# Relational layer schedule: layer-2 pair sums evacuated on the Vector engine, second row products moved into mid-slot, pair sums started one strip earlier

A Trainium2 kernel in raw Bass, reviewed for correctness before it was run.

## The reference

~~~python
import numpy as np
import jax
import jax.numpy as jnp
def _softmax(x, axis=-1):
    return jax.nn.softmax(x, axis=axis)
def _gelu(x):
    return jax.nn.gelu(x, approximate=True)
def _silu(x):
    return jax.nn.silu(x)
def _sigmoid(x):
    return jax.nn.sigmoid(x)
def _layernorm(x, axis=-1, eps=1e-05):
    m = jnp.mean(x, axis=axis, keepdims=True)
    v = jnp.var(x, axis=axis, keepdims=True)
    return (x - m) / jnp.sqrt(v + eps)
def _scatter_add(tgt, idx, src, axis=0):
    return tgt.at[idx].add(src)
def _segment_sum(src, seg, n):
    return jax.ops.segment_sum(src, seg, n)
kernel_name = 'mk_gnn_resnorm_d2_gnn_r32_d59480'
def setup_inputs(seed: int=0):
    np.random.seed(seed)
    _w = jnp.asarray
    def _rec_inputs():
        import jax
        import jax.numpy as jnp
        _gk = jax.random.key(seed)
        x = -0.000202 + 1 * jax.random.normal(jax.random.fold_in(_gk, 1), (3125, 128), jnp.float32)
        src = jax.random.randint(jax.random.fold_in(_gk, 2), (100000,), 0, 3125, jnp.int32)
        dst = jax.random.randint(jax.random.fold_in(_gk, 3), (100000,), 0, 3125, jnp.int32)
        _o = jnp.argsort(dst, stable=True)
        src = src[_o]
        dst = dst[_o]
        edge_type_8 = jax.random.randint(jax.random.fold_in(_gk, 12), (100000,), 0, 8, jnp.int32)
        return (x, src, dst, edge_type_8)
    x, src, dst, edge_type_8 = _rec_inputs()
    def _L0_gnn_setup():
        import jax, jax.numpy as jnp
        import numpy as np
        N = 50000
        E = 25000
        DIN, DH, DOUT, DCTX = (128, 128, 128, 64)
        def gcn_conv(x, src, dst, W, b):
            n = x.shape[0]
            h = x @ W
            loop = jnp.arange(n, dtype=src.dtype)
            s = jnp.concatenate([src, loop])
            d = jnp.concatenate([dst, loop])
            deg = jax.ops.segment_sum(jnp.ones(s.shape, h.dtype), d, num_segments=n)
            dinv = jax.lax.rsqrt(jnp.maximum(deg, 1.0))
            norm = dinv[s] * dinv[d]
            msgs = h[s] * norm[:, None]
            return jax.ops.segment_sum(msgs, d, num_segments=n) + b
        key = jax.random.key(seed)
        ks = jax.random.split(key, 8)
        x = jax.random.normal(ks[0], (N, DIN), jnp.float32)
        edge_index = jax.random.randint(ks[1], (2, E), 0, N, dtype=jnp.int64)
        ctx = jax.random.normal(ks[2], (1, DCTX), jnp.float32)
        init = lambda k, shp, fan: jax.random.normal(k, shp, jnp.float32) / np.sqrt(fan).astype(np.float32)
        W1 = init(ks[3], (DIN, DH), DIN)
        b1 = jnp.zeros((DH,), jnp.float32)
        W2 = init(ks[4], (DH, DOUT), DH)
        b2 = jnp.zeros((DOUT,), jnp.float32)
        Wg = init(ks[5], (DCTX, DOUT), DCTX)
        bg = jnp.zeros((DOUT,), jnp.float32)
        Wb = init(ks[6], (DCTX, DOUT), DCTX)
        return {'x': x, 'ctx': ctx, 'W1': W1, 'b1': b1, 'W2': W2, 'b2': b2, 'Wg': Wg, 'bg': bg, 'Wb': Wb, 'edge_index': edge_index}
    _L0_gnn_all = _L0_gnn_setup()
    _L0_gnn_in = {k: v for k, v in _L0_gnn_all.items() if k in ('ctx', 'W1', 'b1', 'W2', 'b2', 'Wg', 'bg', 'Wb')}
    del _L0_gnn_all
    def _L1_gnn_setup():
        import jax, jax.numpy as jnp
        import numpy as np
        N_ENT = 3125
        def _rgcn_layer(x, W, SW, b, src, dst, rel):
            xt = jnp.einsum('nd,rde->rne', x, W)
            msg = xt[rel, src]
            agg = jax.ops.segment_sum(msg, dst, num_segments=x.shape[0])
            return jax.nn.relu(agg + x @ SW + b)
        key = jax.random.key(seed)
        ks = jax.random.split(key, 8)
        d, R, E = (128, 8, 18750)
        scale = 1.0 / np.sqrt(d)
        return {'entity_emb': jax.random.normal(ks[0], (N_ENT, d), dtype=jnp.float32), 'w1': jax.random.normal(ks[1], (R, d, d), dtype=jnp.float32) * scale, 'sl1': jax.random.normal(ks[2], (d, d), dtype=jnp.float32) * scale, 'b1': jnp.zeros((d,), dtype=jnp.float32), 'w2': jax.random.normal(ks[3], (R, d, d), dtype=jnp.float32) * scale, 'sl2': jax.random.normal(ks[4], (d, d), dtype=jnp.float32) * scale, 'b2': jnp.zeros((d,), dtype=jnp.float32), 'edge_index': jax.random.randint(ks[5], (2, E), 0, N_ENT, dtype=jnp.int64), 'edge_type': jax.random.randint(ks[6], (E,), 0, R, dtype=jnp.int64)}
    _L1_gnn_all = _L1_gnn_setup()
    _L1_gnn_in = {k: v for k, v in _L1_gnn_all.items() if k in ('w1', 'sl1', 'b1', 'w2', 'sl2', 'b2')}
    del _L1_gnn_all
    return {'x': x, 'src': src, 'dst': dst, 'edge_type_8': edge_type_8, 'L0_gnn_ctx': _L0_gnn_in['ctx'], 'L0_gnn_W1': _L0_gnn_in['W1'], 'L0_gnn_b1': _L0_gnn_in['b1'], 'L0_gnn_W2': _L0_gnn_in['W2'], 'L0_gnn_b2': _L0_gnn_in['b2'], 'L0_gnn_Wg': _L0_gnn_in['Wg'], 'L0_gnn_bg': _L0_gnn_in['bg'], 'L0_gnn_Wb': _L0_gnn_in['Wb'], 'L1_gnn_w1': _L1_gnn_in['w1'], 'L1_gnn_sl1': _L1_gnn_in['sl1'], 'L1_gnn_b1': _L1_gnn_in['b1'], 'L1_gnn_w2': _L1_gnn_in['w2'], 'L1_gnn_sl2': _L1_gnn_in['sl2'], 'L1_gnn_b2': _L1_gnn_in['b2']}
def reference(x, src, dst, edge_type_8, L0_gnn_ctx, L0_gnn_W1, L0_gnn_b1, L0_gnn_W2, L0_gnn_b2, L0_gnn_Wg, L0_gnn_bg, L0_gnn_Wb, L1_gnn_w1, L1_gnn_sl1, L1_gnn_b1, L1_gnn_w2, L1_gnn_sl2, L1_gnn_b2):
    import jax
    import jax.numpy as jnp
    def _L0_gnn_ref(x, ctx, W1, b1, W2, b2, Wg, bg, Wb, edge_index):
        import jax, jax.numpy as jnp
        import numpy as np
        N = 50000
        E = 25000
        DIN, DH, DOUT, DCTX = (128, 128, 128, 64)
        def gcn_conv(x, src, dst, W, b):
            n = x.shape[0]
            h = x @ W
            loop = jnp.arange(n, dtype=src.dtype)
            s = jnp.concatenate([src, loop])
            d = jnp.concatenate([dst, loop])
            deg = jax.ops.segment_sum(jnp.ones(s.shape, h.dtype), d, num_segments=n)
            dinv = jax.lax.rsqrt(jnp.maximum(deg, 1.0))
            norm = dinv[s] * dinv[d]
            msgs = h[s] * norm[:, None]
            return jax.ops.segment_sum(msgs, d, num_segments=n) + b
        src, dst = (edge_index[0], edge_index[1])
        gate = jax.nn.sigmoid(ctx @ Wg + bg)
        bias = ctx @ Wb
        h = jax.nn.leaky_relu(gcn_conv(x, src, dst, W1, b1), negative_slope=0.2)
        out = gcn_conv(h, src, dst, W2, b2)
        return out * gate + bias
    def _L1_gnn_ref(entity_emb, w1, sl1, b1, w2, sl2, b2, edge_index, edge_type):
        import jax, jax.numpy as jnp
        import numpy as np
        N_ENT = 3125
        def _rgcn_layer(x, W, SW, b, src, dst, rel):
            xt = jnp.einsum('nd,rde->rne', x, W)
            msg = xt[rel, src]
            agg = jax.ops.segment_sum(msg, dst, num_segments=x.shape[0])
            return jax.nn.relu(agg + x @ SW + b)
        src, dst = (edge_index[0], edge_index[1])
        x = _rgcn_layer(entity_emb, w1, sl1, b1, src, dst, edge_type)
        x = _rgcn_layer(x, w2, sl2, b2, src, dst, edge_type)
        return x
    edge_index = jnp.stack([src, dst])
    x = _layernorm(x + _L0_gnn_ref(x, L0_gnn_ctx, L0_gnn_W1, L0_gnn_b1, L0_gnn_W2, L0_gnn_b2, L0_gnn_Wg, L0_gnn_bg, L0_gnn_Wb, edge_index), axis=-1)
    x = _layernorm(x + _L1_gnn_ref(x, L1_gnn_w1, L1_gnn_sl1, L1_gnn_b1, L1_gnn_w2, L1_gnn_sl2, L1_gnn_b2, edge_index, edge_type_8), axis=-1)
    return x
_drawn_inputs = setup_inputs
def setup_inputs(seed=0):
    import zlib
    import numpy as np
    out = dict(_drawn_inputs(seed))
    spreads = {'L0_gnn_b1': (0.0, 0.287),
     'L0_gnn_b2': (0.0, 0.1),
     'L0_gnn_bg': (0.0, 0.8),
     'L1_gnn_b1': (0.0, 0.708),
     'L1_gnn_b2': (0.0, 2.0)}
    factors = {'L0_gnn_W1': 8.0, 'L0_gnn_Wg': 3.507}
    for name, (base, spread) in spreads.items():
        noise = np.random.default_rng([zlib.crc32(name.encode()), seed]).standard_normal(out[name].shape)
        drawn = base * np.exp(spread * noise) if base else spread * noise
        out[name] = jnp.asarray(drawn.astype(out[name].dtype))
    for name, factor in factors.items():
        out[name] = (out[name] * factor).astype(out[name].dtype)
    return out
~~~

## The kernel before

This version passed the check below.

Parts that the change does not touch are left out, as marked.

~~~python
import concourse.bass as bass
from concourse import mybir
from contextlib import ExitStack
N_NODES, D, R, CTX = 3125, 128, 8, 64
E = 100000
P = 128
TILES = -(-N_NODES // P)
NP = TILES * P
LAST = N_NODES - (TILES - 1) * P
BATCH = 1024
CH = BATCH // P
NB = -(-E // BATCH)
TAIL = E - (NB - 1) * BATCH
FULL = 96
CHUNKS = -(-E // P)
W = 64
PASSES = NP // W
NO_NODE = 8191
LN_EPS = 1e-5
SLOPE = 0.2
BANK = 512
NBLK = -(-NP // BANK)
PARTS = 3
EARLY_SUMS = 4
BLOCK_ORDER = ((1, 2, 3, 4, NBLK - 1, NBLK - 2, 0), (0, NBLK - 2, *range(1, NBLK - 2), NBLK - 1))
BLOCK_BUFFER = ((1, 0, 1, 0, 0, 1, 0), (0, 1, 0, 1, 0, 1, 0))
FEATURES_AFTER = {4: (0, 1), 5: (2, 3, 4), 6: (5,)}
EDGES_AFTER = {4: (0, 1, 2), 5: (3, 4, 5), 6: (6, 7)}
PAIR = 2
GROUPS = -(-NP // (PAIR * P))
STRIPS = GROUPS * P
GKEYS = PAIR * TILES
CELLS = CH * GKEYS
UNITS = NP // (PAIR * CH)
UNIT_BLOCK = BANK // (PAIR * CH)
PAIRS = UNITS // 2
GROUP_PAIRS = P // (2 * CH)
HOT_RING = 2
PREP_SETS = ((0,), (1, 2), (3, 4, 5, 6), (7, 8, 9, 10, 11, 12))
FIRST_COLS = -(-CHUNKS // P)
EARLY = len(PREP_SETS[0]) * P
HALF = 32
HCOLS = HALF * R
RSTRIP = 2 * PAIR
HSTRIPS = HALF // RSTRIP
RKEYS = R * TILES
RCELLS = PAIR * RKEYS
USED, MADE = 36, 48
LAST_BLOCK = 256
RGROUPS = -(-MADE * HALF // (PAIR * P))
RSTRIPS = RGROUPS * P
PER_CHUNK = 4
BACK, WIN = 32, 64
GATHERS, ONEHOTS, HOTS, RINGS = 6, 4, 3, 4
AHEAD = 2
QUAD = 4 * HALF
STAGES3 = 4
STAGES = 8
TBANKS = 6
FAST_STAGES, FAST_BANKS = 6, 4
WIN_BANK = 6
DST, ROW, SRC, EDGE_ARRAYS = range(4)
EDGE_COLS = NB * CH
STAY = (MADE // 2 - 1, USED // 2 - 1)
# ... lines 65 to 100 left out
class Made:
    def __init__(self, slots):
        pairs, others = USED // 2, MADE - USED
        self.buffer, self.number, self.made, self.tenant, begin = [0, 1], [0, 1], [2], [None, None], []
        for w in range(pairs):
            begin.append(HSTRIPS * len(self.number))
            own, held = 2 * ((w + 1) % 2), w - 1 if w else None
            places = [own, own + 1]
            last = w + 1 == pairs
            for n in range(others - 2, others) if last else range((others - 2) * w // (pairs - 1), (others - 2) * (w + 1) // (pairs - 1)):
                self.buffer.append(own + n % 2 if last else own)
                self.number.append(USED + n)
                self.tenant.append(held)
                places = [own + 1, own]
            if w + 1 < pairs:
                for place in places:
                    self.tenant.append(held if place not in self.buffer[begin[w] // HSTRIPS:] else None)
                    self.buffer.append(place)
                    self.number.append(2 * (w + 1) + place % 2)
                self.made.append(len(self.number))
        assert len(self.number) == MADE and sorted(self.number) == list(range(MADE))
        n, gap = TILES * PARTS, 2
        begin.append(max(HSTRIPS * MADE, begin[-1] + 2 * HSTRIPS))
        self.pieces = [[] for _ in range(begin[-1])]
        for w in range(pairs):
            own = begin[w + 1] - begin[w] - gap
            for i in range(own):
                self.pieces[begin[w] + gap + i].append((w, n * i // own, n * (i + 1) // own))
        cost = [max(5, 2 + sum(b - a for _, a, b in p)) for p in self.pieces]
        until = [sum(cost[:k]) for k in range(len(cost) + 1)]
        steps, slots = len(self.pieces), slots - 1
        cuts = [0] + [next(k for k in range(steps + 1) if until[k] * slots >= until[steps] * min(s + 1, slots)) for s in range(1, slots + 1)]
        self.steps = [range(a, b) for a, b in zip(cuts, cuts[1:])] + [range(0)]
        self.quad_slot = [next(s for s, r in enumerate(self.steps) if begin[2 * i + 2] - 1 in r) for i in range(USED // 4)]
    def stores(self, j):
        return self.buffer[:j].count(self.buffer[j])
def spread_sums(slots):
    n, pairs, sums = TILES * PARTS, MADE // 2, []
    for s in range(slots):
        a, b = (n + n * (pairs - 1) * min(t, slots - 3) // (slots - 3) for t in (s, s + 1))
# ... lines 141 to 143 left out
def tile_order(gathers, quad_slots):
# ... lines 145 to 148 left out
    for s in range(gathers.slots):
        if waiting and waiting[0][0] <= s:
            at[s] = waiting.pop(0)[1]
    return at, [t for _, t in waiting]
# ... lines 153 to 165 left out
def gnn_kernel(nc, x, src, dst, rel, ctx_in, W1, b1, W2, b2, Wg, bg, Wb, w1, sl1, rb1, w2, sl2, rb2, out):
    f32, i32, f16, bf16 = mybir.dt.float32, mybir.dt.int32, mybir.dt.float16, mybir.dt.bfloat16
    ALU, ACT, AX = mybir.AluOpType, mybir.ActivationFunctionType, mybir.AxisListType
    table_gcn = nc.dram_tensor("table_gcn", (NP, D), f32).ap()
    tables_rel = [nc.dram_tensor(f"table_rel{n}", (NP * R, D), f32).ap() for n in range(2)]
    rcounts_dram = nc.dram_tensor("rcounts", (MADE, P, TILES * HCOLS), f16).ap()
    counts_dram = [nc.dram_tensor(f"counts{b}", (P, TILES, block_width(b)), f16).ap() for b in range(NBLK)]
    with ExitStack() as stack:
        def sb(name, shape, dt=f32):
            return stack.enter_context(nc.sbuf_tensor(name, shape, dt))
        def sem(name):
            return stack.enter_context(nc.semaphore(name))
# ... lines 178 to 231 left out
        HALF_COLS = TILES * HCOLS
        hot_mem = sb("hot_mem", [P, HALF_COLS], f16)
        PAIR_COLS = 2 * CH * P
# ... lines 235 to 270 left out
        ps = stack.enter_context(nc.psum_tensor("ps", [P, 8, BANK], f32))
# ... lines 272 to 320 left out
        XG = -(-TILES // 4)
        EDGE_LOADS, W_LOADS = 9, 14
        CTX_BANK, DEG_BANK, KEY_BANK, COUNT_BANK, FAULT_BANK = 4, 4, 6, 7, 5
        TURN_BANK, SPREAD_BANK, FEAT_BANK = 4, 5, 6
        SUM_BANK, QUAD_BANK, ROW_BANK, GATHER_BANK = 4, 5, 6, 7
# ... lines 326 to 343 left out
        RESIDENT = (*range(EARLY_SUMS + 2), NBLK, NBLK + 1)
# ... lines 345 to 373 left out
        LOOP_BATCHES = NB * PASSES
        WINDOWS = 4
# ... lines 376 to 382 left out
        TAIL_BANKS = (2, 3, ROW_BANK, 1)
        LEAD_IN, LEAD_ON = 12, 18
# ... lines 385 to 406 left out
        STARTS_AT, KEYS_AT, RELS_AT, FAULTS_AT, FLAG_AT = {1: 0, 2: 2, 3: 8}, {1: 4, 2: 14, 3: 22}, 25, 23, 24
        KEYS_TURNED, RELS_TURNED = {1: 5, 2: 15, 3: 23}, 26
        GATE_AT, ROOTS_AT, TURN_AT = 20, 23, 27
        LOW_AT = TURN_AT + 7
# ... lines 411 to 419 left out
        def key_events_at(h):
# ... lines 421 to 423 left out
                    when = RELS_TURNED
                else:
                    n = next(i for i, groups in enumerate(PREP_SETS) if g in groups)
                    when = KEYS_TURNED[n] + PREP_SETS[n].index(g) // (2 if n == 3 else 1) if n else 0
                if h == when:
                    at.append(e)
            return at
        assert KEYS_TURNED[3] + len(PREP_SETS[3]) // 2 <= RELS_TURNED < TURN_AT and FLAG_AT < TURN_AT
        def strip_pair(k):
            return made.number[k // HSTRIPS] * (HALF // PAIR) + 2 * (k % HSTRIPS)
        def halves_done(s):
            return [j for j in range(MADE) if HSTRIPS * j + HSTRIPS - 1 in made.steps[s]]
        def sums_done(pieces):
            return [w for w, _, end in pieces if end == TILES * PARTS]
        def blocks_done(layer, s):
            return [q for q, end in enumerate(gathers[layer].end_slot) if end == s]
        def ends_batch(layer, q):
            s = gathers[layer].end_slot[q]
            i = max(i for i, entry in enumerate(gathers[layer].in_slot[s]) if entry[3] == q)
            return (s, i) in gathers[layer].batch_end.values()
        def quads_done(layer, s):
            return [i for i, end in enumerate(made.quad_slot if layer == 2 else quads3) if end == s]
        def quad_tile(layer, i):
            return i if layer == 2 else QUAD_ORDER3[i]
        def row_stored(r, h):
            return stored3[(2 * r + h) % STAGES3], 16 * ((2 * r + h) // STAGES3)
        def parts_of(tiles):
            return [parts[:, c, tiles[0]:tiles[-1] + 1, :].rearrange("p t f -> p (t f)") for c in range(PARTS)]
        def split_block(n):
            return n % XG if n < XG else BLOCK_ORDER[n // XG - 1][n % XG]
# ... lines 454 to 473 left out
        def _(sp):
# ... lines 475 to 513 left out
            def store_rows(r):
                for h in range(2):
                    sp.wait_ge(row_second if h else row_first, r + 1)
                    sp.dma_start(table_rows(1, row_order[r], h), stage3[:, (2 * r + h) % STAGES3, :])\
                        .then_inc(stored3[(2 * r + h) % STAGES3], 16)
            def load_pair(p):
                sp.wait_ge(half_summed, PAIRS2 + p - 1)
                for h in range(2):
                    r = 2 * (p % 2) + h
                    sp.dma_start(halves[r], rcounts_dram[2 * PAIR_ORDER3[p] + h, :, :]).then_inc(halves_loaded[r], 16)
            def relational():
                for s in range(slots2):
                    if s - 1 in tile_at:
                        store_rows(row_number[tile_at[s - 1]])
                    for j in halves_done(s):
                        if made.number[j] // 2 in STAY:
                            continue
                        sp.wait_ge(rstrip_copied, HSTRIPS * (j + 1))
                        sp.dma_start(rcounts_dram[made.number[j], :, :], halves[made.buffer[j]]).then_inc(halves_stored[made.buffer[j]], 16)
                sp.wait_ge(half_summed, PAIRS2)
                for r in range(RINGS):
                    sp.wait_ge(halves_stored[r], 16 * (made.buffer.count(r) - 1))
                for t in tiles_left:
                    store_rows(row_number[t])
                at = 0
                for s in range(slots3 + 2):
# ... lines 540 to 543 left out
                    for f in finals_of(s - 2):
                        store_final(f)
                sp.wait_ge(out_stored, 16 * sum(1 + (TILES - 1 in e[3] and len(e[3]) > 1) for e in finals))
            def store_final(f):
                tiles = finals[f][3]
# ... lines 549 to 583 left out
        def _(pool):
# ... lines 585 to 621 left out
            def rest_of(slow):
# ... lines 623 to 629 left out
                if not slow:
                    pool.wait_ge(edges_copied, CH)
                    for layer in (2, 3):
# ... lines 633 to 637 left out
                        for n in range(gathers[layer].slots):
# ... lines 639 to 643 left out
                            for j in range(chunks):
                                if layer == 2 and j % 2 == 0 and n >= AHEAD and made.steps[n - AHEAD]:
                                    steps = made.steps[n - AHEAD]
                                    pool.wait_ge(rstrip_counted, min(steps[0] + len(steps) * j // chunks + 1, MADE * HSTRIPS))
                                    pool.nop(nofuse=True)
                                if layer == 3 and j % 2 == 0 and n >= AHEAD and sums3[n - AHEAD]:
# ... lines 650 to 679 left out
        def _(act):
            act.wait_ge(patterns_ready, 5)
            nc.scalar.activation(warm[:, :], strip_node[:, 0:1], ACT.Copy)
            def copy_columns(e):
                kind, n = key_events[e]
                act.wait_ge(keys_turned, e + 1)
                if kind == "strips":
                    keys = ps[:, KEY_BANK, 0:2 * P].rearrange("p (a s) -> p a s", a=2)
                    nc.scalar.activation(hot_cols[:, :, n * P:(n + 1) * P], keys, ACT.Copy).then_inc(cols_copied, 1)
                    if n < RGROUPS:
                        nc.scalar.activation(rel_cols[:, 0, n * P:(n + 1) * P], keys[:, 0, :], ACT.Copy).then_inc(cols_copied, 1)
                else:
                    nc.scalar.activation(rel_cols[:, 1, n * 3 * P:(n + 1) * 3 * P], ps[:, KEY_BANK, 0:3 * P], ACT.Copy).then_inc(cols_copied, 1)
            def evacuate_units(h):
                b, at = 2 * h // UNIT_BLOCK, 2 * h % UNIT_BLOCK * PAIR * CH
# ... lines 695 to 702 left out
            def copy_early(i):
                b = sum_block[i]
                act.wait_ge(block_summed, i + 1)
                nc.scalar.activation(acc[:, b * BANK:(b + 1) * BANK], ps[:, DEG_BANK + i % 2, 0:BANK], ACT.Copy).then_inc(early_copied, 1)
            def copy_x(g):
                n = block_width(g)
                act.wait_ge(x_turned, g + 1)
                nc.scalar.activation(xT[:, g * BANK:g * BANK + n], ps[:, TURN_BANK, 0:n], ACT.Copy).then_inc(x_copied, 1)
            def copy_dinv(g):
                n = block_width(g)
                act.wait_ge(dinv_spread, g + 1)
                nc.scalar.activation(dinv[:, g * BANK:g * BANK + n], ps[:, SPREAD_BANK, 0:n], ACT.Copy).then_inc(dinv_copied, 1)
            def high_part(n):
                if n < 2 * XG:
                    act.wait_ge(feat_done, n + 1)
                else:
                    act.wait_ge(normed, normed_until[n % XG])
                nc.scalar.activation(split_parts(n)[0], split_features(n), ACT.Copy).then_inc(high_ready, 1)
            def mid_part(n):
                act.wait_ge(rest_ready, n + 1)
                nc.scalar.activation(split_parts(n)[1], split_rest(n), ACT.Copy).then_inc(mid_ready, 1)
            for h in range(PAIRS):
                for e in key_events_at(h):
# ... lines 726 to 746 left out
            def rest_of(slow):
# ... lines 748 to 757 left out
                def copy_table(p):
                    for q in range(rows_before(p), rows_before(p + 1)):
                        if q % 2:
                            act.wait_ge(product_done, q + 1)
                            if q >= FAST_STAGES:
                                act.wait_ge(stored[q % FAST_STAGES], 16 * (q // FAST_STAGES))
                            nc.scalar.activation(fast_stage[:, q % FAST_STAGES, :], ps[:, q % FAST_BANKS, :], ACT.Copy).then_inc(act_evac, 1)
                def gcn_layers():
                    for n in range(XG, 2 * XG):
# ... lines 767 to 778 left out
                def table_copies(layer):
                    for g, kind, k, q in plan[layer]:
# ... lines 781 to 783 left out
                        if kind == "table":
                            n = table_view(layer, k)[1]
                            if q >= STAGES:
                                act.wait_ge(stored[q % STAGES], 16 * (q // STAGES))
                            nc.scalar.activation(stage[:, q % STAGES, 0:n], ps[:, g % TBANKS, 0:n], ACT.Copy).then_inc(act_evac, 1)
                        else:
                            n = block_width(k)
                            own = acc[:, k * BANK:k * BANK + n]
                            if layer < 2:
                                nc.scalar.activation(own, ps[:, g % TBANKS, 0:n], ACT.Copy).then_inc(act_evac, 1)
                            else:
                                nc.scalar.activation(own, ps[:, g % TBANKS, 0:n], ACT.Identity,
                                                     bias=cols[:, 1 + layer:2 + layer]).then_inc(act_evac, 1)
                def turn_counts(k):
                    j, q = k // HSTRIPS, k % HSTRIPS
                    if q == 0 and made.stores(j):
                        act.wait_ge(halves_stored[made.buffer[j]], 16 * made.stores(j))
                        if made.tenant[j] is not None:
                            act.wait_ge(half_summed, made.tenant[j] + 1)
                    act.wait_ge(rstrip_counted, k + 1)
                    to = halves[made.buffer[j]].rearrange("p (t m) -> p t m", t=TILES)[:, :, q * RSTRIP * R:(q + 1) * RSTRIP * R]
                    nc.scalar.activation(to.rearrange("p t (b m) -> p t b m", b=2),
                                         ps[:, 2 * (k % 2):2 * (k % 2) + 2, 0:RCELLS].rearrange("p b (m t) -> p t b m", t=TILES), ACT.Copy)\
                        .then_inc(rstrip_copied, 1)
                def copy_sums(layer, u):
                    act.wait_ge(half_summed, first_pair[layer] + u + 1)
                    ring = 2 if layer == 2 else 4
                    if u >= ring:
                        act.wait_ge(quad_summed, first_quad[layer] + (u - ring) // 2 + 1)
                    at = SUM_SLOTS3[u] if layer == 3 and u < ring else 2 * (u % ring)
                    nc.scalar.activation(relsums[layer][:, at:at + 2, :].rearrange("p h (r d) -> p h d r", r=R),
                                         ps[:, u % 2 if layer == 3 else SUM_BANK, 0:2 * HCOLS].rearrange("p (h d r) -> p h d r", h=2, r=R), ACT.Copy)\
                        .then_inc(half_copied, 1)
                def end_quad(layer, i):
                    act.wait_ge(quad_summed, first_quad[layer] + i + 1)
                    t = quad_tile(layer, i)
                    nc.scalar.activation(tin[:, t * QUAD:(t + 1) * QUAD], ps[:, QUAD_BANK, 0:QUAD], ACT.Relu,
                                         bias=cols[:, 1 + layer:2 + layer]).then_inc(quad_out, 1)
                def end_block(layer, q):
                    a, b = gathers[layer].blocks[q]
                    act.wait_ge(gather_summed, first_block[layer] + q + 1)
                    if ends_batch(layer, q):
                        act.sem_inc(batch_done, 1)
                    nc.scalar.activation(tin[:, a:b], ps[:, GATHER_BANK, 0:b - a], ACT.Relu,
                                         bias=cols[:, 1 + layer:2 + layer]).then_inc(gather_out, 1)
                def tile_parts(r, bank, high):
                    t = row_order[r]
                    if high:
                        act.wait_ge(tile_turned, r + 1)
                        nc.scalar.activation(parts3[0][:, t * D:(t + 1) * D], ps[:, bank, 0:P], ACT.Copy).then_inc(tile_high, 1)
                    else:
                        act.wait_ge(tile_rest, r + 1)
                        nc.scalar.activation(parts3[1][:, t * D:(t + 1) * D], rest3[:, r % 2, :], ACT.Copy).then_inc(tile_mid, 1)
                def second_rows(r, bank):
                    act.wait_ge(row_product, 2 * r + 2)
                    if 2 * r + 1 >= STAGES3:
                        done, n = row_stored(r, 1)
                        act.wait_ge(done, n)
                    nc.scalar.activation(stage3[:, (2 * r + 1) % STAGES3, :], ps[:, bank, :], ACT.Copy).then_inc(row_second, 1)
                def group_root(f):
                    tiles = slice(finals[f][3][0], finals[f][3][-1] + 1)
                    act.wait_ge(spread_ready, f + 1)
                    nc.scalar.activation(std[:, tiles], mv[:, tiles, 1], ACT.Sqrt, bias=eps[:, 0:1]).then_inc(root_ready, 1)
                def relational():
                    for s in range(slots2):
                        before_ = row_number[tile_at[s - 1]] if s - 1 in tile_at else None
                        if before_ is not None:
                            tile_parts(before_, QUAD_BANK, True)
                        for k in made.steps[s]:
                            if k < MADE * HSTRIPS:
                                turn_counts(k)
                            for u in sums_done(made.pieces[k]):
                                copy_sums(2, u)
                        if before_ is not None:
                            second_rows(before_, ROW_BANK)
                            tile_parts(before_, QUAD_BANK, False)
                        for q in blocks_done(2, s):
                            end_block(2, q)
                        for i in quads_done(2, s):
                            end_quad(2, i)
                    for n, t in enumerate(tiles_left):
                        r = row_number[t]
                        tile_parts(r, 4 + r % 2, True)
                        second_rows(r, TAIL_BANKS[2 * n + 1])
                        tile_parts(r, 4 + r % 2, False)
                    copy_sums(3, 0)
                    for s in range(slots3):
                        for u in sums_done(sums3[s]):
                            copy_sums(3, u)
                        for f in finals_of(s - 1):
                            group_root(f)
                        for q in blocks_done(3, s):
                            end_block(3, q)
                        for i in quads_done(3, s):
                            end_quad(3, i)
                    for f in finals_of(slots3 - 1):
                        group_root(f)
                if not slow:
                    gcn_layers()
                    relational()
                    return
                def number_rows(batch, u, rows):
                    nc.scalar.activation(idx[:, u, :], edges[:, rows, bass.ds(batch, 1), :].rearrange("p a c -> p (a c)"),
                                         ACT.Copy).then_inc(idx_ready, 1)
                for loop, layer in enumerate(gather_layers(slow)):
                    table_copies(layer)
# ... lines 890 to 901 left out
        def _(pe):
# ... lines 903 to 973 left out
            def early_product(i, k):
# ... lines 975 to 982 left out
                if k == TILES * PARTS:
                    nc.tensor.matmul(total, layer_self[0][:, :], tin[:, b * BANK:b * BANK + n], start=False, stop=True).then_inc(block_summed, 1)
                    return
                t, c = k // PARTS, k % PARTS
# ... lines 987 to 1010 left out
            def rest_of(slow):
# ... lines 1012 to 1135 left out
                def count_rstrip(k):
# ... lines 1137 to 1142 left out
                    last.then_inc(rstrip_counted, 1)
                def sum_product(layer, u, k, ends_quarter=False):
                    bank = u % 2 if layer == 3 else SUM_BANK
                    if k == 0:
                        if layer == 2:
                            pe.wait_ge(low_ready, 3 * XG)
                            pe.wait_ge(rstrip_copied, HSTRIPS * made.made[u])
                            if u:
                                pe.wait_ge(half_copied, u)
                        else:
                            for r in (2 * (u % 2), 2 * (u % 2) + 1) if u >= 2 else ():
# ... lines 1154 to 1156 left out
                            if u == 1:
                                pe.wait_ge(row_first, TILES)
                                pe.wait_ge(row_second, TILES)
                            if u >= 2:
                                pe.wait_ge(half_copied, PAIRS2 + u - 1)
                    t, c = k // PARTS, k % PARTS
                    if layer == 3:
# ... lines 1164 to 1169 left out
                    if k == TILES * PARTS - 1:
                        last.then_inc(half_summed, 1)
                    elif ends_quarter:
                        last.then_inc(quarter_summed, 1)
                def add_message(layer, s, i):
# ... lines 1175 to 1193 left out
                    elif own.batch_end[batch] == (s, i):
                        last.then_inc(batch_done, 1)
                def sum_and_add(layer, s, products_, first, end, sums_of=None):
                    messages = len(gathers[layer].in_slot[s])
                    quarters = [len(products_) * q // 4 - 1 for q in range(1, 5)] if layer == 3 and products_ else []
# ... lines 1199 to 1203 left out
                def end_quad(layer, i):
                    m, first = first_quad[layer] + i, 0 if layer == 2 else 4 * (i % 2)
                    pe.wait_ge(half_copied, first_pair[layer] + (QUAD_END3[i] + 1 if layer == 3 else 2 * i + 2))
                    t = quad_tile(layer, i)
                    if m:
                        pe.wait_ge(quad_out, m)
                    nc.tensor.matmul(ps[:, QUAD_BANK, 0:QUAD], layer_self[layer][:, :], layer_in[layer][:, t * QUAD:(t + 1) * QUAD],
                                     start=True, stop=False)
                    for r in range(R):
                        last = nc.tensor.matmul(ps[:, QUAD_BANK, 0:QUAD].rearrange("p (u d) -> p u d", u=4), layer_w[layer][:, r, :],
                                                relsums[layer][:, first:first + 4, r * HALF:(r + 1) * HALF], start=False, stop=(r == R - 1))
                    last.then_inc(quad_summed, 1)
                def turn_tile(r, bank):
                    t = row_order[r]
                    if t < USED // 4:
                        pe.wait_ge(quad_out, t + 1)
                    else:
                        pe.wait_ge(gather_out, 1 + next(q for q, (a, b) in enumerate(gathers[2].blocks) if a <= t * P < b))
                    nc.tensor.transpose(ps[:, bank, 0:P], tin[:, t * P:(t + 1) * P], ident[:, :]).then_inc(tile_turned, 1)
                def row_products(r, h, bank):
                    t = row_order[r]
                    nc.tensor.matmul(ps[:, bank, :], tin[:, t * P:(t + 1) * P], wr2[:, 4 * h:4 * h + 4, :].rearrange("p r f -> p (r f)"),
                                     start=True, stop=True).then_inc(row_product, 1)
                def relational():
                    for s in range(slots2):
                        in_step = [[(u, i) for u, a, b in made.pieces[k] for i in range(a, b)] for k in made.steps[s]]
                        products_, at = [p for step in in_step for p in step], 0
                        for k, step in zip(made.steps[s], in_step):
                            if k < MADE * HSTRIPS:
                                count_rstrip(k)
                            sum_and_add(2, s, products_, at, at + len(step))
                            at += len(step)
                        if s - 1 in tile_at:
                            r = row_number[tile_at[s - 1]]
                            pe.wait_ge(row_first, r + 1)
                            row_products(r, 1, ROW_BANK)
                        if s == slots2 - 1:
                            assert not products_
                            sum_and_add(2, s, [(0, k) for k in range(LEAD_IN)], 0, LEAD_IN, 3)
                        elif not products_:
                            for i in range(len(gathers[2].in_slot[s])):
                                add_message(2, s, i)
                        for i in quads_done(2, s):
                            turned = len([t for t in tile_at if t < s])
                            if turned:
                                pe.wait_ge(tile_rest, turned)
                            end_quad(2, i)
                        if s in tile_at:
                            r = row_number[tile_at[s]]
                            done = len([i for t in range(s + 1) for i in quads_done(2, t)])
                            if done:
# ... lines 1255 to 1260 left out
                    for k in range(LEAD_IN, LEAD_ON):
                        sum_product(3, 0, k)
                    pe.wait_ge(half_copied, PAIRS2)
                    pe.wait_ge(quad_out, USED // 4)
                    pe.wait_ge(tile_rest, TILES - 2)
# ... lines 1266 to 1311 left out
        def _(dve):
            steps = [0]
            def then(ins):
                steps[0] += 1
                ins.then_inc(dve_step, 1)
                dve.wait_ge(dve_step, steps[0])
            nc.vector.memset(firsts_i[:, :], NO_NODE).then_inc(firsts_cleared, 1)
            nc.vector.memset(raw_cols[FULL:NB, 0:BATCH + 1].bitcast(i32), NO_NODE).then_inc(edges_cleared, 1)
# ... lines 1320 to 1327 left out
            def spread(columns, n):
                return columns.unsqueeze(2).to_broadcast([P, columns.shape[1], n])
            def find_before(first, end):
                for j in range(FIRST_COLS):
                    last = nc.vector.tensor_scalar(before[:, j, first:end], strip_row[:, first:end], firsts_f[:, j:j + 1], None, ALU.is_gt)
# ... lines 1333 to 1473 left out
            def rest_of(slow):
# ... lines 1475 to 1609 left out
                def table_copies(layer):
                    for g, kind, k, q in plan[layer]:
# ... lines 1612 to 1619 left out
                        else:
# ... lines 1621 to 1624 left out
                            else:
                                nc.vector.tensor_scalar(own, ps[:, g % TBANKS, 0:n], cols[:, 1 + layer:2 + layer], None,
                                                        ALU.add).then_inc(dve_evac, 1)
                def strip_hots(k):
                    u, first = k % HOTS, strip_pair(k)
                    if k >= HOTS:
                        dve.wait_ge(rstrip_counted, k - HOTS + 1)
                    for c in range(2):
                        nc.vector.tensor_scalar(rlow_hot[:, u, c, :], cell_h[:, 0:P], rel_cols[:, 0, first + c:first + c + 1], 0.0,
                                                ALU.subtract, ALU.is_equal)
                    for c in range(2):
                        last = nc.vector.tensor_scalar(rcell_hot[:, u, c, :], cell_h[:, :], rel_cols[:, 1, first + c:first + c + 1], 0.0,
                                                       ALU.subtract, ALU.is_equal)
                    last.then_inc(rhots_ready, 1)
                def node_onehots(layer, n):
                    m = first_batch[layer] + n
                    first, chunks = gathers[layer].chunks(n)
                    if m >= ONEHOTS:
                        dve.wait_ge(batch_done, m - ONEHOTS + 1)
                    nc.vector.tensor_tensor(nodehot[:, m % ONEHOTS, 0:chunks, :], cell_h[:, 0:WIN].unsqueeze(1).to_broadcast([P, chunks, WIN]),
                                            spread(chunk_of[DST][:, first:first + chunks], WIN), ALU.is_equal).then_inc(node_hots, 1)
                def first_rows(r, bank):
                    dve.wait_ge(row_product, 2 * r + 1)
                    if 2 * r >= STAGES3:
                        done, n = row_stored(r, 0)
                        dve.wait_ge(done, n)
                    nc.vector.tensor_copy(stage3[:, (2 * r) % STAGES3, :], ps[:, bank, :]).then_inc(row_first, 1)
                def rest_part(r, bank):
                    t = row_order[r]
# ... lines 1654 to 1661 left out
                def add_input(f):
# ... lines 1663 to 1666 left out
                    else:
                        dve.wait_ge(quad_out, first_quad[3] + i + 1)
                    nc.vector.tensor_tensor(tin[:, at], tin[:, at], xT[:, at], ALU.add).then_inc(sum_ready, 1)
                def norm_final(f):
# ... lines 1671 to 1685 left out
                def relational():
                    for k in range(HOTS - 1):
                        strip_hots(k)
                    dve.wait_ge(low_ready, 3 * XG)
                    node_onehots(2, 0)
                    for s in range(slots2):
                        if s - 1 in tile_at:
                            first_rows(row_number[tile_at[s - 1]], ROW_BANK)
                        if s - 2 in tile_at:
                            low_part(row_number[tile_at[s - 2]])
                        if s - 1 in tile_at:
                            rest_part(row_number[tile_at[s - 1]], QUAD_BANK)
                        for k in made.steps[s]:
                            if k + HOTS - 1 < MADE * HSTRIPS:
                                strip_hots(k + HOTS - 1)
                        if s + 1 < slots2:
                            node_onehots(2, s + 1)
                    for s in (slots2, slots2 + 1):
                        if s - 1 in tile_at and s - 1 < slots2:
                            first_rows(row_number[tile_at[s - 1]], ROW_BANK)
                        if s - 2 in tile_at:
                            low_part(row_number[tile_at[s - 2]])
                        if s - 1 in tile_at and s - 1 < slots2:
                            rest_part(row_number[tile_at[s - 1]], QUAD_BANK)
                    for n, t in enumerate(tiles_left):
                        r = row_number[t]
                        if n:
                            low_part(r - 1)
                        first_rows(r, TAIL_BANKS[2 * n])
                        rest_part(r, 4 + r % 2)
                    low_part(row_number[tiles_left[-1]])
                    node_onehots(3, 0)
                    for u in range(STAGES3):
# ... lines 1719 to 1732 left out
                for loop, layer in enumerate(gather_layers(slow)):
# ... lines 1734 to 1746 left out
                    elif layer == 2:
                        nc.vector.tensor_scalar(tin[:, :], acc[:, 0:NP], 0.0, None, ALU.max).then_inc(tin_ready, 1)
                    else:
                        nc.vector.scalar_tensor_tensor(out=acc[:, 0:NP], in0=acc[:, 0:NP], scalar=0.0, in1=xT[:, :],
# ... lines 1751 to 1754 left out
_INS = ['x', 'src', 'dst', 'edge_type_8', 'L0_gnn_ctx', 'L0_gnn_W1', 'L0_gnn_b1', 'L0_gnn_W2', 'L0_gnn_b2', 'L0_gnn_Wg',
        'L0_gnn_bg', 'L0_gnn_Wb', 'L1_gnn_w1', 'L1_gnn_sl1', 'L1_gnn_b1', 'L1_gnn_w2', 'L1_gnn_sl2', 'L1_gnn_b2']
def kernel(**inputs):
# ... lines 1758 to 1763 left out
    for name in _INS:
        a = _np.ascontiguousarray(inputs[name])
        arrays[f"in_{name}"] = a
        args[name] = nc.dram_tensor(f"in_{name}", a.shape, _mybir.dt.from_np(a.dtype), kind="ExternalInput").ap()
    out = nc.dram_tensor("out_0", (N_NODES, D), _mybir.dt.float32, kind="ExternalOutput").ap()
# ... lines 1769 to 1772 left out
~~~

## The change

The change takes load off the Scalar engine in the first relational layer. The PSUM pair sums in `SUM_BANK` are now copied to `relsums[2]` by the Vector engine, one strip step after the step that finishes them. The second half of each table row is multiplied and evacuated in the middle of a slot's strip steps instead of after them. Each pair's products also start one strip after its counts are complete instead of two, which spreads the work more evenly over the slots.

~~~diff
--- before.py
+++ after.py
@@ -118,9 +118,9 @@
                     self.buffer.append(place)
                     self.number.append(2 * (w + 1) + place % 2)
                 self.made.append(len(self.number))
         assert len(self.number) == MADE and sorted(self.number) == list(range(MADE))
-        n, gap = TILES * PARTS, 2
+        n, gap = TILES * PARTS, 1
         begin.append(max(HSTRIPS * MADE, begin[-1] + 2 * HSTRIPS))
         self.pieces = [[] for _ in range(begin[-1])]
         for w in range(pairs):
             own = begin[w + 1] - begin[w] - gap
@@ -432,8 +432,12 @@
         def strip_pair(k):
             return made.number[k // HSTRIPS] * (HALF // PAIR) + 2 * (k % HSTRIPS)
         def halves_done(s):
             return [j for j in range(MADE) if HSTRIPS * j + HSTRIPS - 1 in made.steps[s]]
+        def row_step(s):
+            steps = made.steps[s]
+            return steps[(len(steps) - 1) // 2] if steps and s - 1 in tile_at else None
+        copy_step = {k + 1: w for k, pieces in enumerate(made.pieces) for w, _, end in pieces if end == TILES * PARTS}
         def sums_done(pieces):
             return [w for w, _, end in pieces if end == TILES * PARTS]
         def blocks_done(layer, s):
             return [q for q, end in enumerate(gathers[layer].end_slot) if end == s]
@@ -804,16 +808,15 @@
                     to = halves[made.buffer[j]].rearrange("p (t m) -> p t m", t=TILES)[:, :, q * RSTRIP * R:(q + 1) * RSTRIP * R]
                     nc.scalar.activation(to.rearrange("p t (b m) -> p t b m", b=2),
                                          ps[:, 2 * (k % 2):2 * (k % 2) + 2, 0:RCELLS].rearrange("p b (m t) -> p t b m", t=TILES), ACT.Copy)\
                         .then_inc(rstrip_copied, 1)
-                def copy_sums(layer, u):
-                    act.wait_ge(half_summed, first_pair[layer] + u + 1)
-                    ring = 2 if layer == 2 else 4
-                    if u >= ring:
-                        act.wait_ge(quad_summed, first_quad[layer] + (u - ring) // 2 + 1)
-                    at = SUM_SLOTS3[u] if layer == 3 and u < ring else 2 * (u % ring)
-                    nc.scalar.activation(relsums[layer][:, at:at + 2, :].rearrange("p h (r d) -> p h d r", r=R),
-                                         ps[:, u % 2 if layer == 3 else SUM_BANK, 0:2 * HCOLS].rearrange("p (h d r) -> p h d r", h=2, r=R), ACT.Copy)\
+                def copy_sums3(u):
+                    act.wait_ge(half_summed, PAIRS2 + u + 1)
+                    if u >= 4:
+                        act.wait_ge(quad_summed, first_quad[3] + (u - 4) // 2 + 1)
+                    at = SUM_SLOTS3[u] if u < 4 else 2 * (u % 4)
+                    nc.scalar.activation(relsums[3][:, at:at + 2, :].rearrange("p h (r d) -> p h d r", r=R),
+                                         ps[:, u % 2, 0:2 * HCOLS].rearrange("p (h d r) -> p h d r", h=2, r=R), ACT.Copy)\
                         .then_inc(half_copied, 1)
                 def end_quad(layer, i):
                     act.wait_ge(quad_summed, first_quad[layer] + i + 1)
                     t = quad_tile(layer, i)
@@ -851,11 +854,12 @@
                             tile_parts(before_, QUAD_BANK, True)
                         for k in made.steps[s]:
                             if k < MADE * HSTRIPS:
                                 turn_counts(k)
-                            for u in sums_done(made.pieces[k]):
-                                copy_sums(2, u)
-                        if before_ is not None:
+                            if before_ is not None and k == row_step(s):
+                                second_rows(before_, ROW_BANK)
+                                tile_parts(before_, QUAD_BANK, False)
+                        if before_ is not None and row_step(s) is None:
                             second_rows(before_, ROW_BANK)
                             tile_parts(before_, QUAD_BANK, False)
                         for q in blocks_done(2, s):
                             end_block(2, q)
@@ -865,12 +869,12 @@
                         r = row_number[t]
                         tile_parts(r, 4 + r % 2, True)
                         second_rows(r, TAIL_BANKS[2 * n + 1])
                         tile_parts(r, 4 + r % 2, False)
-                    copy_sums(3, 0)
+                    copy_sums3(0)
                     for s in range(slots3):
                         for u in sums_done(sums3[s]):
-                            copy_sums(3, u)
+                            copy_sums3(u)
                         for f in finals_of(s - 1):
                             group_root(f)
                         for q in blocks_done(3, s):
                             end_block(3, q)
@@ -1223,8 +1227,11 @@
                 def row_products(r, h, bank):
                     t = row_order[r]
                     nc.tensor.matmul(ps[:, bank, :], tin[:, t * P:(t + 1) * P], wr2[:, 4 * h:4 * h + 4, :].rearrange("p r f -> p (r f)"),
                                      start=True, stop=True).then_inc(row_product, 1)
+                def second_row(r):
+                    pe.wait_ge(row_first, r + 1)
+                    row_products(r, 1, ROW_BANK)
                 def relational():
                     for s in range(slots2):
                         in_step = [[(u, i) for u, a, b in made.pieces[k] for i in range(a, b)] for k in made.steps[s]]
                         products_, at = [p for step in in_step for p in step], 0
@@ -1232,12 +1239,12 @@
                             if k < MADE * HSTRIPS:
                                 count_rstrip(k)
                             sum_and_add(2, s, products_, at, at + len(step))
                             at += len(step)
-                        if s - 1 in tile_at:
-                            r = row_number[tile_at[s - 1]]
-                            pe.wait_ge(row_first, r + 1)
-                            row_products(r, 1, ROW_BANK)
+                            if k == row_step(s):
+                                second_row(row_number[tile_at[s - 1]])
+                        if s - 1 in tile_at and row_step(s) is None:
+                            second_row(row_number[tile_at[s - 1]])
                         if s == slots2 - 1:
                             assert not products_
                             sum_and_add(2, s, [(0, k) for k in range(LEAD_IN)], 0, LEAD_IN, 3)
                         elif not products_:
@@ -1635,8 +1642,15 @@
                     for c in range(2):
                         last = nc.vector.tensor_scalar(rcell_hot[:, u, c, :], cell_h[:, :], rel_cols[:, 1, first + c:first + c + 1], 0.0,
                                                        ALU.subtract, ALU.is_equal)
                     last.then_inc(rhots_ready, 1)
+                def copy_sums2(u):
+                    dve.wait_ge(half_summed, u + 1)
+                    if u >= 2:
+                        dve.wait_ge(quad_summed, (u - 2) // 2 + 1)
+                    at = 2 * (u % 2)
+                    nc.vector.tensor_copy(relsums[2][:, at:at + 2, :].rearrange("p h (r d) -> p h d r", r=R),
+                                          ps[:, SUM_BANK, 0:2 * HCOLS].rearrange("p (h d r) -> p h d r", h=2, r=R)).then_inc(half_copied, 1)
                 def node_onehots(layer, n):
                     m = first_batch[layer] + n
                     first, chunks = gathers[layer].chunks(n)
                     if m >= ONEHOTS:
@@ -1697,8 +1711,12 @@
                             rest_part(row_number[tile_at[s - 1]], QUAD_BANK)
                         for k in made.steps[s]:
                             if k + HOTS - 1 < MADE * HSTRIPS:
                                 strip_hots(k + HOTS - 1)
+                            if k in copy_step:
+                                copy_sums2(copy_step[k])
+                        if len(made.pieces) in copy_step and made.steps[s] and made.steps[s][-1] + 1 == len(made.pieces):
+                            copy_sums2(copy_step[len(made.pieces)])
                         if s + 1 < slots2:
                             node_onehots(2, s + 1)
                     for s in (slots2, slots2 + 1):
                         if s - 1 in tile_at and s - 1 < slots2:
~~~

## The check

The check is the build for the chip, then a run in the instruction-level simulator with its race detector on. The run must end, and the outputs must be finite and agree with the reference within bounds. The ways it can end:

A. it passes
B. a data race: two accesses to the same memory (SBUF, PSUM or DRAM) that nothing orders, a PSUM bank conflict among them
C. a semaphore race: a wait that different increments can meet, or an increment or clear that is not ordered with a wait and can change what the wait sees
D. deadlock or hang: instructions wait on each other for ever, whether the build finds the cycle, the simulator stops, or the run times out
E. NaN or inf turns up in an output or on the way
F. wrong values: finite, but they differ from the reference by more than the check allows
G. a read of memory that was never written or still holds another tile's data, or an access out of bounds
H. the build refuses the kernel: no space, an operand or instruction that the hardware rules do not allow, or a check of the builder such as low-precision accumulation
I. the chip stops the program with an error

## The review, before the run

**Gap of one strip.** Pair `w` now starts at step `begin[w]+1`. `sum_product` still waits `rstrip_copied >= HSTRIPS * made.made[u]`, which equals `begin[w]`. The Scalar engine reaches that count by turning strip `begin[w]-1`. Safe.

**`SUM_BANK`.** The PE writes it and the Vector engine now reads it after `half_summed >= u+1`. The next pair, `u+1`, waits `half_copied >= u+1`. Ordered both ways.

**`relsums[2]`.** `copy_sums2(u)` waits `quad_summed >= (u-2)//2+1` before it reuses a half, and `end_quad` waits `half_copied`. Indices match the old code with ring 2. Safe.

**`half_copied` with two producers.** The Vector engine makes the first 18 increments and the Scalar engine the rest. The PE waits `half_copied, PAIRS2` before it finishes pair 0 of layer 3, so the two phases do not mix.

**Mid-slot rows.** `second_row` waits `row_first`, which the Vector engine produces at the start of the slot. `second_rows` and `tile_parts(..., False)` wait on the PE and on `rest_part`, both reachable. The PE and the Scalar engine use the same `row_step`. Safe.

**Placement of the copy.** This deserves the least trust. `copy_step` maps `k + 1` to the pair that ends at `k`, so the Vector engine copies pair `w` at step `begin[w+1]`. The PE's `end_quad(2, i)` runs at the end of the slot that holds step `begin[2i+2]-1`, and it waits `half_copied >= 2i+2`. If a slot cut falls exactly at `begin[2i+2]`, the copy belongs to the next slot. There the Vector engine first runs `first_rows(row_number[tile_at[s - 1]], ROW_BANK)`, which waits `row_product >= 2r+1`. The PE issues that product only under `if s in tile_at`, after `end_quad` in slot `s`. Each would then wait for the other.

**Do the cuts coincide?**
- A pair followed by two halves has 16 steps and costs 5 + 15·7 = 110. One followed by three halves has 24 steps and costs 5 + 17·5 + 6·6 = 126. The first 16 steps cost 80.
- There are 8 of the former and 10 of the latter, so the total is 2220.
- Layer 2 gathers nodes from 1152 on. With `PER_CHUNK` 4 and `BACK` 32, that is about chunks 281 to 781, or 63 batches. This is inferred, because the gather class is left out. The costs are then divided by 62.
- Cuts fall at multiples of 35.806. `begin[6]` is step 136 at cost 788, and step 135 is at 782. The 22nd multiple is 787.74, so slot 20 ends with step 135 and slot 21 starts with step 136.
- `begin[10]` is at cost 1260, the step before it is at 1253, and the 35th multiple is 1253.23. That is a second coincidence, at the end of slot 33.
- The other quads do not coincide, except the last. It is covered by the special branch for `len(made.pieces)`, which copies before the slot ends.

**Is slot 20 in `tile_at`?** If the first gather block is 512 nodes, [1152, 1664), its last chunk is about 423, in slot 17. Its four tiles are taken one per slot from 17 or 18, so slot 20 is occupied. If the block instead ends at 1536, the next block's tiles occupy slots 30 to 33, and slot 33 is hit. A 256-wide first block could escape both if a tile only becomes ready in the slot after its quad.

**The cycle at slot 20.** The PE waits in `end_quad(2, 2)` for `half_copied >= 6`. The Vector engine, at the top of slot 21, waits for the row product the PE has yet to issue. `copy_sums2(5)` lies behind that wait. The old Scalar copy ran in step 135 itself, inside slot 20, so it could not meet this.

**Numerics and shapes.** The same view is copied by `tensor_copy` instead of `activation` Copy. Neither introduces a new rounding concern, and no uninitialised read appears.

Chances: A 24, B 4, C 2, D 64, E 1, F 2, G 1, H 1, I 1.

Forecast: D

## The result

The version deadlocked.

~~~text
DeadlockException: Deadlock detected!
simulate(): machine quiescent with 7 timeline(s) still parked — deadlock:
  core 0 I-11887: parked on SemWait { wait: SyncWait { sync_type: semaphore, id: 194, ant_name: Some("half_copied"), wait_mode: sem_ge_imm, wait_value: Some(6), wait_reg: None }, receive_overhead_ns: 12 }
  core 0 I-1696: parked on SemWait { wait: SyncWait { sync_type: semaphore, id: 183, ant_name: Some("rstrip_counted"), wait_mode: sem_ge_imm, wait_value: Some(137), wait_reg: None }, receive_overhead_ns: 8 }
  core 0 I-19590: parked on SemWait { wait: SyncWait { sync_type: semaphore, id: 203, ant_name: Some("row_product"), wait_mode: sem_ge_imm, wait_value: Some(9), wait_reg: None }, receive_overhead_ns: 11 }
  core 0 I-274: parked on SemWait { wait: SyncWait { sync_type: semaphore, id: 204, ant_name: Some("row_first"), wait_mode: sem_ge_imm, wait_value: Some(5), wait_reg: None }, receive_overhead_ns: 0 }
  core 0 I-5932: parked on SemWait { wait: SyncWait { sync_type: semaphore, id: 196, ant_name: Some("quad_summed"), wait_mode: sem_ge_imm, wait_value: Some(3), wait_reg: None }, receive_overhead_ns: 8 }
  core 0 I-5934: parked on DeviceAcquire { device: Engine { engine: Activation, component: WAIT_STAGE }, role: OTHER, parts: DeviceParts { mask: 65535, mode: 0 } }
  core 0 I-5937: parked on DeviceAcquire { device: Engine { engine: Activation, component: WAIT_STAGE }, role: OTHER, parts: DeviceParts { mask: 65535, mode: 0 } }
  Core 0: PE waits for ACT, ACT waits for PE.
  The program has branches, so an instruction said to be still to come may never run.
  Core 0: PE is stuck at I-11887 (EventSemaphore, just before kernel.py:1214): half_copied (Sem194) is 5 and must be >= 6. ACT I-6653 (Activation, kernel.py:817) would add 1, but comes 375 instructions after I-5932, where ACT is stuck; 36 more instructions would add to it.
  Core 0: ACT is stuck at I-5932 (Activation, kernel.py:823): quad_summed (Sem196) is 2 and must be >= 3. PE I-11896 (Matmult, kernel.py:1217) would add 1, but comes 9 instructions after I-11887, where PE is stuck; 18 more instructions would add to it.
  Core 0: SP is stuck at I-274 (DMACopy, kernel.py:521): row_first (Sem204) is 4 and must be >= 5. DVE I-19591 (TensorCopy, kernel.py:1665) would add 1, but comes 1 instruction after I-19590, where DVE is stuck; 20 more instructions would add to it.
[cut]
~~~

## The repair

A later version passed the same check. Against the failing version:

~~~diff
--- before.py
+++ after.py
@@ -430,19 +430,18 @@
             return at
         assert KEYS_TURNED[3] + len(PREP_SETS[3]) // 2 <= RELS_TURNED < TURN_AT and FLAG_AT < TURN_AT
         def strip_pair(k):
             return made.number[k // HSTRIPS] * (HALF // PAIR) + 2 * (k % HSTRIPS)
         def halves_done(s):
             return [j for j in range(MADE) if HSTRIPS * j + HSTRIPS - 1 in made.steps[s]]
         def row_step(s):
             steps = made.steps[s]
             return steps[(len(steps) - 1) // 2] if steps and s - 1 in tile_at else None
-        copy_step = {k + 1: w for k, pieces in enumerate(made.pieces) for w, _, end in pieces if end == TILES * PARTS}
         def sums_done(pieces):
             return [w for w, _, end in pieces if end == TILES * PARTS]
         def blocks_done(layer, s):
             return [q for q, end in enumerate(gathers[layer].end_slot) if end == s]
         def ends_batch(layer, q):
             s = gathers[layer].end_slot[q]
             i = max(i for i, entry in enumerate(gathers[layer].in_slot[s]) if entry[3] == q)
             return (s, i) in gathers[layer].batch_end.values()
         def quads_done(layer, s):
@@ -1706,22 +1705,22 @@
                         if s - 1 in tile_at:
                             first_rows(row_number[tile_at[s - 1]], ROW_BANK)
                         if s - 2 in tile_at:
                             low_part(row_number[tile_at[s - 2]])
                         if s - 1 in tile_at:
                             rest_part(row_number[tile_at[s - 1]], QUAD_BANK)
                         for k in made.steps[s]:
                             if k + HOTS - 1 < MADE * HSTRIPS:
                                 strip_hots(k + HOTS - 1)
-                            if k in copy_step:
-                                copy_sums2(copy_step[k])
-                        if len(made.pieces) in copy_step and made.steps[s] and made.steps[s][-1] + 1 == len(made.pieces):
-                            copy_sums2(copy_step[len(made.pieces)])
+                            for u in sums_done(made.pieces[k - 1]) if k > made.steps[s][0] else ():
+                                copy_sums2(u)
+                        for u in sums_done(made.pieces[made.steps[s][-1]]) if made.steps[s] else ():
+                            copy_sums2(u)
                         if s + 1 < slots2:
                             node_onehots(2, s + 1)
                     for s in (slots2, slots2 + 1):
                         if s - 1 in tile_at and s - 1 < slots2:
                             first_rows(row_number[tile_at[s - 1]], ROW_BANK)
                         if s - 2 in tile_at:
                             low_part(row_number[tile_at[s - 2]])
                         if s - 1 in tile_at and s - 1 < slots2:
                             rest_part(row_number[tile_at[s - 1]], QUAD_BANK)
~~~

## Which parts matter

Each of these was run through the same check:

- only the part of the repair at lines 1715 to 1718 (from `if k in copy_step:`) of the failing version: passed the check

## Why

The fault is where the Vector engine places the layer-2 copy.

`copy_step = {k + 1: w ...}` files the copy of pair `w` under the step after the one that ends it. `if k in copy_step:` runs it in whichever slot holds that later step. For the second pair of a quad, the PE consumes the copy at the end of the slot that holds the pair's last step: `made.quad_slot` picks the slot containing `begin[2 * i + 2] - 1`, and `end_quad` waits `half_copied` at `2 * i + 2`. When a slot ends exactly on that step, the copy moves into the next slot.

**The message places this at the third quad.** `half_copied` is 5 and must reach 6, so `i = 2` and the missing copy is `copy_sums2(5)`. Pair 5 begins at step 112 and has 24 steps, so it ends at step 135 and its copy is filed under step 136.

One parked wait is `rstrip_counted` at 137. By elimination it is on the Pool queue, so at most 136 strips (0 to 135) had been counted. The PE counts every strip of a slot before it reaches `end_quad`. Step 136 is therefore not in that slot, and the slot, call it S, ends at step 135.

**Code order of the cycle:**
- PE, slot S: the strip steps, then `end_quad(2, 2)`, where it waits for `half_copied`. Only after that comes `if s in tile_at:`, whose branch (partly left out) must issue the first product of row 4.
- Vector engine, slot S+1: first `first_rows`, which waits `row_product, 2 * r + 1`. That is 9, so `r = 4`. Only after that come the step loop and `copy_sums2(5)` at step 136.
- The Vector engine is at the top of S+1, since the product wanted at the top of S was issued in S−1. So the PE waits for a copy behind the Vector engine's wait, and the Vector engine waits for a product behind the PE's wait.

**Who is in the cycle.** The tool's summary "PE waits for ACT, ACT waits for PE" names a different partner. The ACT instruction it cites at line 817 is a later `copy_sums3`. The remaining increments are 13 in layer 2 and 24 in layer 3. Their sum, 37, matches the printed one plus "36 more instructions", so the Vector engine's copies are among them, and `copy_sums2(5)` comes first in program order. ACT, parked in its own `end_quad`, and SP, parked on `row_first` at 5, are held up behind the cycle.

**The repair.** The new loop copies what step `k - 1` ended only `if k > made.steps[s][0]`. After the loop it copies what the slot's last step ended. A copy can then never leave its pair's slot. `copy_sums2(5)` lands at the end of S, ahead of `first_rows` for row 4. Its own waits can be met there: `half_summed` at 6 comes from step 135, before the PE's wait, and `quad_summed` at 2 is already reached. This cures the cycle.

The replacement of the lines from `if k in copy_step:` alone passed the check. Deleting the `copy_step` definition only removes a name no longer used. The failing version's special case for `len(made.pieces)` already did this for the very last pair; the repair does it for every slot.

**Not settled.** The number of slots and the contents of `tile_at` are left out. The run stopped before it could show whether the pair ending at step 215 would also have hung. Whether restoring `gap` to 2 would have moved the cut away was not run, and it would not remove the hazard.

## On a chip

The chip would hang too: PE and Vector engine each stand at a semaphore wait whose increment lies behind the other's wait, and no timing frees them. This rests on the order of the code and on the Trainium skill's "Debugging Trainium Hangs", which lists an unsatisfiable set of semaphore waits as a cause of kernel hangs.

## The review in hindsight

The forecast was right. The deciding step was to treat the one-step delay as a possible change of slot: "If a slot cut falls exactly at `begin[2i+2]`, the copy belongs to the next slot." It was followed by what stands in front of the copy there, `first_rows`, and by the PE's order in the slot before.

The arithmetic on step costs then found the boundary at step 136. The run agrees: `half_copied` stood at 5 against 6, and a wait on `rstrip_counted` was parked at 137. The cycle described, with `copy_sums2(5)` behind the Vector engine's row wait, is the one the printed waits support.

The slot numbers 20 and 33 rest on a slot count that the review marked as inferred. The run confirms the step at which the slot ends, not those numbers. The doubt over `tile_at` could not be closed from the printed lines.

## What to carry to other kernels

When work moves to another engine and is delayed by one step, check whether the delay can carry it across an outer boundary, such as a slot, at whose end another engine waits for the result. Compute the boundaries with real numbers: the fault shows only where a cut meets the end of a pair, and here the first two quads went through before the third one hung. List what the new engine must pass before it reaches the delayed work, and look for a wait there on the very engine that needs the result. A deadlock report may name a later producer of the same semaphore, so find the next increment in program order before settling who holds whom.
